# A change to a kernel

A Trainium2 kernel in raw Bass. Each change is traced through the code before it is run; then its result is given, and at the end why.

## The inputs

From the reference program:

~~~python
kernel_name = 'mk_decoder_postln_d1_seqx_r4_1db7b8'
~~~

The reference program's inputs, by name, type and shape:

~~~text
x: float32 [8, 512, 256]
ctx_1024: float32 [8, 512, 256]
L0_attn_Wq: float32 [256, 256]
L0_attn_Wkv: float32 [256, 512]
L0_attn_q_g: float32 [16]
L0_attn_q_b: float32 [16]
L0_attn_k_g: float32 [16]
L0_attn_k_b: float32 [16]
L0_attn_Wwin: float32 [256, 32]
L0_attn_bwin: float32 [32]
L0_attn_Wout: float32 [256, 256]
L0_ffn_router_w: float32 [8, 256]
L0_ffn_expert_w1: float32 [8, 1024, 256]
L0_ffn_expert_w2: float32 [8, 256, 1024]
~~~

## The kernel

This version passes the check below. Parts that the changes do not touch are left out, as marked.

~~~python
from contextlib import ExitStack
import concourse.bass as bass
from concourse import mybir
F32 = mybir.dt.float32
I32 = mybir.dt.int32
U32 = mybir.dt.uint32
BF16 = mybir.dt.bfloat16
F16 = mybir.dt.float16
ALU = mybir.AluOpType
ACT = mybir.ActivationFunctionType
AX = mybir.AxisListType
P = 128
B, L, E = 8, 512, 256
T = B * L
C = E // P
H, D = 16, 16
K = 17
R = K // 2
CHUNK = T // P
ROWS = CHUNK + 2 * R
GROUPS = 4
GROUP = CHUNK // GROUPS
PER = L // CHUNK
QKVW = 3 * E + 2 * H
EPS = 1e-5
SCALE = D ** -0.5
PENALTY = 1e4
W0 = (K + 1) // 2
WEIGHT_LOADS = 16 * (4 * C + 5 + 2)
QT = L // P
TILES = T // P
MASKED = 1e10
LOW = 10856
N_EXP, TOP, F = 8, 2, 1024
FB = F // P
EW = C * F
PIECES = CHUNK
PIECE = N_EXP * EW // PIECES
F32_BIAS, F32_MANT = 127, 23
TOP_BITS = 15
X_BITS = 11
SLOTS = TOP * T // P + N_EXP
EXP_BITS = N_EXP.bit_length() - 1
PART = TOP * T // P // 4
AT_IDENT = 0
AT_REACH = AT_IDENT + P
AT_MASK = AT_REACH + K
AT_BELOW = AT_MASK + P
AT_COUNT = AT_BELOW + P
AT_TILE = AT_COUNT + P
AT_ROW = AT_TILE + TOP * TILES
AT_SPILL = AT_ROW + 1
N_CONST = AT_SPILL + 1
def host_consts():
# ... lines 55 to 67 left out
    return np.ascontiguousarray(np.concatenate(parts, axis=1).astype(np.float32))
def steps(eng, n, body, peeled=2, start=0, unrolled=2):
    first = max(start, peeled)
    for t in range(start, first):
        body(t, t % 2, t // 2)
    if first < n:
        with eng.Fori(first // unrolled, n // unrolled) as i:
            for v in range(unrolled):
                body(unrolled * i + v, v % 2, unrolled // 2 * i + v // 2)
def quads(eng, n, body, peeled=4):
    for t in range(peeled):
        body(t, t % 4, t // 4)
    with eng.Fori(peeled // 4, n // 4) as i:
        for v in range(4):
            body(4 * i + v, v, i)
def past(t, k):
    return not isinstance(t, int) or t >= k
def group(ap, g):
    return ap[:, g * GROUP:(g + 1) * GROUP]
def row(ap, t):
    return ap[:, bass.ds(t, 1)]
def decoder_layer(nc, x, x_steps, ctx, ctx_t, Wq, Wkv, q_g, q_b, k_g, k_b, Wwin, bwin, Wout,
                  router_t, w1_t, w2_t, shape_consts, out):
    stack = ExitStack()
    with stack:
        def sb(name, shape, dt=F32):
            return stack.enter_context(nc.sbuf_tensor(name, shape, dt))
        def sem(name):
            return stack.enter_context(nc.semaphore(name))
        x1_dram = nc.dram_tensor("x1_dram", [T, E], F32, kind="Internal").ap()
# ... lines 98 to 100 left out
        arena = sb("arena", [P, LOW + (CHUNK + 2 * ROWS) * E])
# ... lines 102 to 105 left out
        def carve(region, start, *shape):
            n = 1
            for m in shape:
                n *= m
            names = " ".join("abcd"[:len(shape)])
            ap = region[:, start:start + n]
            if len(shape) > 1:
                ap = ap.rearrange(f"p ({names}) -> p {names}", **dict(zip("abcd", shape)))
            return ap
        def next_low(phase, *shape):
            start = low_used.get(phase, 0)
            n = 1
            for m in shape:
                n *= m
            low_used[phase] = start + n
            assert start + n <= LOW, (phase, start + n)
            return carve(low, start, *shape)
# ... lines 123 to 130 left out
        x2_dram = nc.dram_tensor("x2_dram", [T, E], F32, kind="Internal").ap()
# ... lines 132 to 152 left out
        slot_src = carve(mid, keep_at, SLOTS).bitcast(I32)
        slot_dst = carve(mid, keep_at + SLOTS, SLOTS).bitcast(I32)
# ... lines 155 to 171 left out
        slot_pair = carve(mid, rest_at, SLOTS).bitcast(I32)
# ... lines 173 to 178 left out
        sum_dram = nc.dram_tensor("sum_dram", [T + P, E], F32, kind="Internal").ap()
        sum_group = sum_dram[0:T, :].rearrange("(g l) e -> g l e", l=QT * P)
        out_group = out.rearrange("(g l) e -> g l e", l=QT * P)
        gate_dram = nc.dram_tensor("gate_dram", [TOP * T, 1], F32, kind="Internal").ap()
        w_f32 = carve(big, 0, N_EXP, 2, EW)
        arena16 = arena[:, :].bitcast(F16)
        w_low = arena16[:, 2 * LOW:2 * LOW + 4 * N_EXP * EW].rearrange("p (e k x) -> p e k x", k=2, x=2 * EW)
        w_high = arena16[:, 2 * LOW - EW:2 * LOW - EW + 4 * N_EXP * EW].rearrange("p (e k x) -> p e k x", k=2, x=2 * EW)
        w_parts = arena16[:, 2 * LOW - EW:2 * LOW - EW + 4 * N_EXP * EW].rearrange("p (e k x) -> p e k x", k=4, x=EW)
        scale_at = rest_at + 2 * TOP * TILES
        scale_bits = carve(mid, scale_at, 8).bitcast(I32)
        w_scale = carve(mid, scale_at, 8)
        w1_scale, w2_scale, up_scale, hid_scale, y_scale1, y_scale2 = (w_scale[:, k:k + 1] for k in range(6))
        w_exp = carve(mid, scale_at + 8, 2).bitcast(I32)
        assert scale_at + 10 <= 2 * K * E
        src_col = next_low("experts", 4, 1).bitcast(I32)
        dst_col = next_low("experts", 4, 1).bitcast(I32)
        pair_col = next_low("experts", 4, 1).bitcast(I32)
        gate_col = next_low("experts", 4, 1)
        rows = next_low("experts", 4, E)
        rows_hi = next_low("experts", 2, E // 2).bitcast(F16)
        rows_lo = next_low("experts", 2, E // 2).bitcast(F16)
        hid = next_low("experts", 2, F)
        hid_hi = next_low("experts", 2, F // 2).bitcast(F16)
        hid_lo = next_low("experts", 2, F // 2).bitcast(F16)
        y_side = next_low("experts", 2, E)
        y_rows = next_low("experts", 4, E)
        assert low_used["experts"] <= LOW - EW // 2
        sum3 = next_low("end", 2, QT, E)
        out_rows = next_low("end", 2, QT, E)
        stats3 = next_low("end", 2, QT, 6)
        mean3 = next_low("end", 2, QT)
        rstd3 = next_low("end", 2, QT)
        q_all = carve(big, 0, CHUNK, E)
        k_all = carve(big, CHUNK * E, ROWS, E)
        v_all = carve(big, (CHUNK + ROWS) * E, ROWS, E)
        qk_prod = mid[:, 0:K * E]
        av_prod = [carve(mid, K * E, W0, E), carve(mid, (K + W0) * E, K - W0, E)]
        act_qk = carve(mid, 0, 2, 2 * E)
        cen_qk = carve(mid, 4 * E, 2, 2 * E)
        sq_qk = carve(mid, 8 * E, 2, 2 * E)
        head_var = carve(mid, 12 * E, CHUNK, 2 * H)
# ... lines 221 to 249 left out
        psum = stack.enter_context(nc.psum_tensor("psum", [P, 8, 512], F32))
# ... lines 251 to 288 left out
        moment_step = sem("moment_step")
# ... lines 290 to 294 left out
        prob_made = sem("prob_made")
        head_mean_summed = sem("head_mean_summed")
        silu_y_made = sem("silu_y_made")
        res_summed = sem("res_summed")
        qk_multiplied = sem("qk_multiplied")
        qk_summed = sem("qk_summed")
        penalised = sem("penalised")
        peak_found = sem("peak_found")
        total_found = sem("total_found")
        pool_waited = sem("pool_waited")
        dve_waited = sem("dve_waited")
        normed2 = sem("normed2")
        stats2_done = sem("stats2_done")
        stats3_done = sem("stats3_done")
        slot_hits = sem("slot_hits")
        slot_tiles = sem("slot_tiles")
        x1t_done = sem("x1t_done")
        tok_copied = sem("tok_copied")
        s_done = sem("s_done")
# ... lines 314 to 351 left out
        spot_int = sem("spot_int")
        spot_parts = sem("spot_parts")
        spot_back = sem("spot_back")
        rows_marked = sem("rows_marked")
        slots_marked = sem("slots_marked")
        table_done = sem("table_done")
        slot_step = sem("slot_step")
        routed = sem("routed")
        past_made = sem("past_made")
        src_copied = sem("src_copied")
        dst_copied = sem("dst_copied")
        rows_t_done = sem("rows_t_done")
        rows_high = sem("rows_high")
        rows_low = sem("rows_low")
        up_done = sem("up_done")
        gelu_done = sem("gelu_done")
        hid_high = sem("hid_high")
        hid_low = sem("hid_low")
        down_done = sem("down_done")
        y_copied = sem("y_copied")
        y_beside = sem("y_beside")
        gates_turned = sem("gates_turned")
        gates_copied = sem("gates_copied")
        f_tables_stored = sem("f_tables_stored")
        pair_copied = sem("pair_copied")
        gate_loaded = [sem("gate_loaded0"), sem("gate_loaded1"), sem("gate_loaded2"), sem("gate_loaded3")]
        out_ready = sem("out_ready")
        shift3_made = sem("shift3_made")
        x1_loaded = [sem("x1_loaded0"), sem("x1_loaded1")]
        ctx_loaded = [sem("ctx_loaded0"), sem("ctx_loaded1")]
        out_stored = [sem("out_stored0"), sem("out_stored1")]
        rows_loaded = [sem("rows_loaded0"), sem("rows_loaded1"), sem("rows_loaded2"), sem("rows_loaded3")]
        x2_stored = [sem("x2_stored0"), sem("x2_stored1")]
        y_loaded = [sem("y_loaded0"), sem("y_loaded1")]
        y_added = sem("y_added")
        block = stack.enter_context(nc.Block())
        @block.sync
        def _(sp):
            sp.dma_start(consts[:, :], shape_consts).then_inc(weights_loaded, 16)
            for c in range(C):
                for w, a in ((Wq, 0), (Wkv, E), (Wwin, 3 * E)):
                    sp.dma_start(w_in[:, c, a:a + w.shape[1]], w[c * P:(c + 1) * P, :]).then_inc(weights_loaded, 16)
                sp.dma_start(w_out[:, c, :], Wout[c * P:(c + 1) * P, :]).then_inc(weights_loaded, 16)
# ... lines 395 to 399 left out
            def load_x_step(t, u, i):
                if past(t, 2):
                    sp.wait_ge(qkv_done, t - 1)
                src = x_steps[bass.ds(t, 1)].rearrange("a (c q) p -> q (a c) p", q=P)
                sp.dma_start(x_step[:, u], src).then_inc(x_step_loaded[u], 16)
# ... lines 405 to 407 left out
            for kv, left in ((v_all, False), (v_all, True), (k_all, False), (k_all, True)):
                if kv is k_all:
                    sp.wait_ge(k_ready, GROUPS if left else R // GROUP)
                for b in range(B):
                    a, z = b * PER, (b + 1) * PER
# ... lines 413 to 416 left out
            def load_x_res(t, u, i):
                if past(t, 1):
                    sp.wait_ge(w_squared, 2 * t)
                for k, w in enumerate((w1_t, w2_t)):
                    parts = w.rearrange("e r c -> (e r c)").rearrange("(n p x) -> n p x", p=P, x=PIECE)
                    sp.dma_start(w_piece[:, k, :], parts[bass.ds(t, 1)].rearrange("a p x -> p (a x)")).then_inc(w_piece_loaded, 16)
                if past(t, 2):
                    sp.wait_ge(res_kept, t - 1)
                sp.dma_start(x_res[:, u, :], x_chunk[:, bass.ds(t, 1), :].rearrange("p a e -> p (a e)")).then_inc(x_res_loaded[u], 16)
            steps(sp, CHUNK, load_x_res)
            for g in range(GROUPS):
# ... lines 428 to 433 left out
            def load_sequence(b, u, i):
# ... lines 435 to 440 left out
                else:
                    sp.wait_ge(x1_stored, 16 * GROUPS)
                sp.dma_start(x1_n[:, u], x1_seq[bass.ds(b, 1)].rearrange(rows_of, p=P)).then_inc(x1_loaded[u], 16)
                sp.dma_start(ctx_ts[:, u], ctx_t[bass.ds(b, 1)].rearrange("a (c p) l -> p (a c) l", p=P)).then_inc(ctx_loaded[u], 16)
                sp.dma_start(ctx_sb[:, u], ctx[bass.ds(b, 1)].rearrange(rows_of, p=P)).then_inc(ctx_loaded[u], 16)
                for k, (w, x) in enumerate(((w1_t, F), (w2_t, E))):
                    sp.dma_start(w_f32[:, bass.ds(b, 1), k, :].rearrange("p a (r x) -> p (a r) x", x=x),
                                 w[bass.ds(b, 1)].rearrange("a (r p) x -> p (a r) x", p=P)).then_inc(w_loaded, 16)
                if past(b, 1):
                    store_x2(b - 1, 1 - u)
            def store_x2(b, u):
                sp.wait_ge(x2_ready, QT * (b + 1))
                sp.dma_start(x2_seq[bass.ds(b, 1)].rearrange("a (t p) e -> p (a t) e", p=P),
                             x2[:, bass.ds(QT * b, QT), :]).then_inc(x2_stored[u], 16)
            steps(sp, B, load_sequence)
            store_x2(B - 1, 1)
            for u in (0, 1):
                sp.wait_ge(x2_stored[u], 16 * (B // 2))
            sp.dma_start(sum_dram[0:T, :].rearrange("(p s) e -> p (s e)", p=P),
                         x2_dram.rearrange("(p s) e -> p (s e)", p=P)).then_inc(f_tables_stored, 16)
            sp.dma_start(sum_dram[T:T + P, :], x2_dram[0:P, :]).then_inc(f_tables_stored, 16)
            sp.wait_ge(gates_copied, 1)
            sp.dma_start(gate_dram.rearrange("(j p) a -> j (p a)", p=P),
                         gates_t[0:TOP * TILES, :]).then_inc(f_tables_stored, 16)
            def load_sums(g, u, i):
                if past(g, 2):
                    sp.wait_ge(out_ready, QT * (g - 1))
                sp.dma_start(sum3[:, u], sum_group[bass.ds(g, 1)].rearrange(
                    "a (p t) e -> p (a t) e", p=P)).then_inc(y_loaded[u], 16)
            sp.wait_ge(y_added, 16 * SLOTS)
            steps(sp, TILES // QT, load_sums)
            for u in (0, 1):
                sp.wait_ge(out_stored[u], 16 * (TILES // QT // 2))
        @block.tensor
        def _(pe):
            pe.wait_ge(weights_loaded, WEIGHT_LOADS)
            pe.wait_ge(fills_made, 2)
            def project(t, u, i):
                pe.wait_ge(x_step_loaded[u], 16 * i + 16)
                if past(t, 2):
# ... lines 481 to 512 left out
            def transpose_x1(u, c):
                for t in range(QT):
                    last = nc.tensor.transpose(psum[:, 4 + c, t * P:(t + 1) * P], x1_n[:, u, t, c * P:(c + 1) * P], ident)
                last.then_inc(x1t_done, 1)
# ... lines 517 to 557 left out
            def transpose_x2(b, b_u):
                pe.wait_ge(normed2, QT * (b + 1))
                for c in range(C):
                    for t in range(QT):
                        last = nc.tensor.transpose(psum[:, 6 + c, t * P:(t + 1) * P],
                                                   x1_n[:, b_u, t, c * P:(c + 1) * P], ident)
                last.then_inc(x2t_done, 1)
            def route(b):
                pe.wait_ge(x2t_copied, b + 1)
                for t in range(QT):
                    for c in range(C):
                        last = nc.tensor.matmul(psum[:, 7, t * N_EXP:(t + 1) * N_EXP], x2_t[:, c, t * P:(t + 1) * P],
                                                router_w[:, c, :], start=(c == 0), stop=(c == C - 1))
                last.then_inc(router_done, 1)
# ... lines 572 to 597 left out
            def block_of(w, e, k, at, n):
                return w[:, bass.ds(e, 1), k, at:at + n].rearrange("p a n -> p (a n)")
            def transpose_rows(s, v, i):
                pe.wait_ge(rows_loaded[v], 16 * i + 16)
                for c in range(C):
                    last = nc.tensor.transpose(psum[:, v % 2, c * P:(c + 1) * P], rows[:, v, c * P:(c + 1) * P], ident)
                last.then_inc(rows_t_done, 1)
            def up(u, e, j):
                dst = psum[:, 2 + 2 * u + j // 4, j % 4 * P:(j % 4 + 1) * P]
                for k, (w, x) in enumerate(((w_high, rows_hi), (w_high, rows_lo), (w_low, rows_hi))):
                    for c in range(C):
                        last = nc.tensor.matmul(dst, block_of(w, e, 0, c * F + j * P, P), x[:, u, c * P:(c + 1) * P],
                                                start=(k == 0 and c == 0), stop=(k == 2 and c == C - 1))
                return last
            def down(u, e, j):
                both = w_parts[:, bass.ds(e, 1), 2:4, j * E:(j + 1) * E].rearrange("p a k n -> p (a k) n")
                high = w_parts[:, bass.ds(e, 1), 2:3, j * E:(j + 1) * E].rearrange("p a k n -> p (a k) n")
                nc.tensor.matmul(psum[:, 6 + u, :], hid_hi[:, u, j * P:(j + 1) * P], both, start=(j == 0), stop=False,
                                 skip_group_check=True)
                return nc.tensor.matmul(psum[:, 6 + u, E:2 * E], hid_lo[:, u, j * P:(j + 1) * P], high, start=False,
                                        stop=(j == FB - 1), skip_group_check=True)
# ... lines 619 to 634 left out
            def expert(word, at):
                pair, second = divmod(at, 2)
                return (word >> (EXP_BITS * (second - 2 * pair))) & (N_EXP - 1)
            def load_word(i):
                return pe.value_load(slot_word[0:1, bass.ds(i, 1)], min_val=0, max_val=N_EXP ** 8 - 1)
            def four_lots(i):
                word = load_word(2 * i + 1)
                for v in range(4):
                    s, u = 4 * i + v, v % 2
                    transpose_rows(s, v, i)
                    products(s, u, expert(word, v - 3) if past(s, 1) else None, expert(word, v - 5) if past(s, 3) else None)
# ... lines 646 to 654 left out
        def _(act):
            def square(t, u):
                act.wait_ge(centred, t + 1)
                if past(t, 2):
                    act.wait_ge(var_done, t - 1)
                nc.scalar.activation(sq_qk[:, u, :], cen_qk[:, u, :], ACT.Square).then_inc(squared, 1)
            def silu(t, u, i):
                act.wait_ge(qkv_done, t + 1)
                if past(t, 2):
                    act.wait_ge(centred, t - 1)
                nc.scalar.activation(act_qk[:, u, :], psum[:, u, :], ACT.Silu)
                nc.scalar.activation(row(v_all, t + R), psum[:, 2 + u:3 + u, 0:E], ACT.Silu)
                nc.scalar.activation(row(win, t), psum[:, 2 + u:3 + u, E:E + 2 * H], ACT.Silu).then_inc(silu_done, 1)
                if past(t, 1):
                    square(t - 1, 1 - u)
            def head_roots(g):
                act.wait_ge(var_eps, g + 1)
                nc.scalar.activation(group(head_rstd, g), group(head_var, g), ACT.Sqrt).then_inc(root_done, 1)
# ... lines 673 to 696 left out
            def window(t, u, i):
                act.wait_ge(score_ready, t + 1)
                nc.scalar.activation(score[:, u, :], score[:, u, :], ACT.Exp, scale=SCALE).then_inc(exp_done, 1)
                if past(t, 2):
                    mixed_out(t - 2, u)
                if past(t, 3):
                    keep(t - 3, 1 - u)
                square_weights(t, u, i)
            def square_weights(t, u, i):
                act.wait_ge(w_piece_loaded, 32 * t + 32)
                for k in range(2):
                    nc.scalar.activation(w_piece[:, k, :], w_piece[:, k, :], ACT.Square,
                                         accum_out=w_squares[:, k, bass.ds(t, 1)]).then_inc(w_squared, 1)
            def keep(t, u):
                act.wait_ge(res_done, t + 1)
                nc.scalar.activation(row(q_all, t), x_res[:, u:u + 1, :], ACT.Copy)
                nc.scalar.activation(row(stats, t), bn6[:, u:u + 1, :], ACT.Copy).then_inc(res_kept, 1)
            def norm1(g):
                act.wait_ge(norm1_shift, g + 1)
                for t in range(g * GROUP, (g + 1) * GROUP):
                    nc.scalar.activation(q_all[:, t, :], q_all[:, t, :], ACT.Identity, bias=mean1[:, t:t + 1],
                                         scale=rstd1[:, t:t + 1]).then_inc(x1_ready, 1)
            for g in range(GROUPS):
                steps(act, (g + 1) * GROUP, window, 6, g * GROUP)
# ... lines 721 to 728 left out
            def copy_x1t(b):
                for c in range(C):
                    act.wait_ge(x1t_done, 2 * b + c + 1)
                    if past(b, 2):
                        act.wait_ge(router_done, b - 1)
                    nc.scalar.activation(x1_t[:, c, :], psum[:, 4 + c, :], ACT.Copy).then_inc(tok_copied, 1)
# ... lines 735 to 737 left out
                def exp(t):
                    act.wait_ge(peak_ready, 2 * b + t // (QT // 2) + 1)
                    if t >= 2:
                        act.wait_ge(pt_done, QT * b + t - 1)
                    elif past(b, 1):
                        act.wait_ge(pt_done, QT * b + t - 1)
                    nc.scalar.activation(probs[:, t % 2, 0:(t + 1) * P], psum[:, t, 0:(t + 1) * P], ACT.Exp,
                                         bias=bias2[:, u, t:t + 1], scale=1.0 / E ** 0.5,
                                         accum_out=row_sum[:, u, t:t + 1]).then_inc(exp2_done, 1)
                def copy(t):
                    act.wait_ge(pt_done, QT * b + t + 1)
                    if t < 2 and past(b, 1):
                        act.wait_ge(router_done, b)
                    if t >= 2:
                        act.wait_ge(av_done, QT * b + t - 1)
                    elif past(b, 1):
                        act.wait_ge(av_done, QT * b + t - 1)
                    nc.scalar.activation(probs_t[:, t % 2, 0:t + 1, :], psum[:, 4 + t % 2, 0:(t + 1) * P].rearrange(
                        "p (k n) -> p k n", n=P), ACT.Copy).then_inc(pt_copied, 1)
# ... lines 757 to 771 left out
            def high_part(e, k):
                act.wait_ge(w_multiplied, 2 * e + k + 1)
                if k or past(e, 1):
                    act.wait_ge(w_low_made, 2 * e + k)
                nc.scalar.activation(w_high[:, bass.ds(e, 1), k, 0:EW], w_f32[:, bass.ds(e, 1), k, :],
                                     ACT.Copy).then_inc(w_high_made, 1)
            def keep_x2(b, u):
                act.wait_ge(normed2, QT * (b + 1))
                nc.scalar.activation(x2[:, bass.ds(QT * b, QT), :], x1_n[:, u], ACT.Copy).then_inc(x2_ready, QT)
            def x2_transposed(b):
                act.wait_ge(x2t_done, b + 1)
                nc.scalar.activation(x2_t[:, :, :], psum[:, 6:8, :], ACT.Copy).then_inc(x2t_copied, 1)
# ... lines 784 to 794 left out
            nc.scalar.activation(top_v[:, 1, :], top_v[:, 1, :], ACT.Exp).then_inc(gap_exp, 1)
            def lot(s, v, i):
                u = v % 2
                act.wait_ge(rows_t_done, s + 1)
                nc.scalar.activation(rows_hi[:, u, :], psum[:, u, 0:E], ACT.Copy, scale=2.0 ** X_BITS).then_inc(rows_high, 1)
                if past(s, 3):
                    result_beside(s - 3, (v + 1) % 4, i if v == 3 else i - 1)
                if past(s, 1):
                    gelu(s - 1, 1 - u)
            def result_beside(s, v, i):
                u = v % 2
                act.wait_ge(down_done, s + 1)
                act.wait_ge(gate_loaded[v], 16 * i + 16)
                if past(s, 2):
                    act.wait_ge(y_copied, s - 1)
                nc.scalar.activation(y_side[:, u, :], psum[:, 6 + u, E:2 * E], ACT.Identity,
                                     scale=gate_col[:, v, :]).then_inc(y_beside, 1)
            def gelu(s, u):
                act.wait_ge(up_done, s + 1)
                if past(s, 2):
                    act.wait_ge(hid_low, s - 1)
                nc.scalar.activation(hid[:, u, :].rearrange("p (h f) -> p h f", h=2), psum[:, 2 + 2 * u:4 + 2 * u, :], ACT.Gelu,
                                     scale=up_scale).then_inc(gelu_done, 1)
            for i in range(TOP * TILES // PART):
                act.wait_ge(slot_tiles, i + 1)
                nc.scalar.activation(is_slot[:, i * PART:(i + 1) * PART, SLOTS:], is_slot[:, i * PART:(i + 1) * PART, SLOTS:],
                                     ACT.Copy, scale=consts[:, AT_ROW:AT_ROW + 1]).then_inc(slots_marked, 1)
            act.wait_ge(gates_turned, 1)
            nc.scalar.activation(gates_t[0:TOP * TILES, :], psum[0:TOP * TILES, 3, 0:P], ACT.Copy).then_inc(gates_copied, 1)
            act.wait_ge(routed, 1)
            quads(act, SLOTS, lot, 8)
            result_beside(SLOTS - 3, 1, SLOTS // 4 - 1)
            gelu(SLOTS - 1, 1)
            result_beside(SLOTS - 2, 2, SLOTS // 4 - 1)
            result_beside(SLOTS - 1, 3, SLOTS // 4 - 1)
            def norm3(g, u, i):
                if past(g, 2):
                    act.wait_ge(out_stored[u], 16 * i)
                act.wait_ge(shift3_made, g + 1)
                for t in range(QT):
                    nc.scalar.activation(out_rows[:, u, t, :], sum3[:, u, t, :], ACT.Identity, bias=mean3[:, u, t:t + 1],
                                         scale=rstd3[:, u, t:t + 1]).then_inc(out_ready, 1)
                act.wait_ge(out_ready, QT * (g + 1))
                act.dma_start(out_group[bass.ds(g, 1)].rearrange("a (p t) e -> p (a t) e", p=P),
                              out_rows[:, u]).then_inc(out_stored[u], 16)
            steps(act, TILES // QT, norm3)
        @block.gpsimd
        def _(pool):
            def done(ins, signal, count):
                ins.then_inc(signal, 1)
                pool.wait_ge(signal, count)
            nc.gpsimd.memset(k_all[:, 0:R, :], 0.0).then_inc(halo_zeroed, 1)
            nc.gpsimd.memset(k_all[:, R + CHUNK:ROWS, :], 0.0).then_inc(halo_zeroed, 1)
            nc.gpsimd.memset(v_all[:, 0:R, :], 0.0).then_inc(halo_zeroed, 1)
            nc.gpsimd.memset(v_all[:, R + CHUNK:ROWS, :], 0.0).then_inc(halo_zeroed, 1)
            nc.gpsimd.memset(ones_pp[:, :], 1.0).then_inc(fills_made, 1)
            nc.gpsimd.memset(minus_half[:, :], -0.5).then_inc(fills_made, 1)
            pool.wait_ge(fills_made, 2)
            def gain_qk(t, u, i):
                pool.wait_ge(centred, t + 1)
                for m, dst in enumerate((row(q_all, t), row(k_all, t + R))):
                    heads = cen_qk[:, u, m * E:(m + 1) * E].rearrange("p (h d) -> p h d", d=D)
                    nc.gpsimd.tensor_tensor(dst.rearrange("p a (h d) -> p (a h) d", d=D), heads,
                                            gains[:, m:m + 1, :].to_broadcast([P, H, D]), ALU.mult).then_inc(gained, 1)
            pool.wait_ge(weights_loaded, WEIGHT_LOADS)
            def finish_queries(g):
                pool.wait_ge(gained, 2 * GROUP * (g + 1))
                pool.wait_ge(rstd_heads, g + 1)
                part = group(q_all, g).rearrange("p s (h d) -> p s h d", d=D)
                scale = group(head_rstd, g)[:, :, 0:H].unsqueeze(3)
                done(nc.gpsimd.tensor_tensor(part, part, scale.to_broadcast([P, GROUP, H, D]), ALU.mult), q_scaled, g + 1)
                part = group(q_all, g).rearrange("p s (h d) -> p (s h) d", d=D)
                nc.gpsimd.tensor_tensor(part, part, biases[:, 0:1, :].to_broadcast([P, GROUP * H, D]), ALU.add).then_inc(q_ready, 1)
            for g in range(GROUPS):
                steps(pool, (g + 1) * GROUP, gain_qk, 2, g * GROUP)
# ... lines 870 to 885 left out
            def silu(t, u):
                pool.wait_ge(y_parts, t + 1)
                nc.gpsimd.tensor_tensor(tanh_y[:, u, :], tanh_y[:, u, :], y_sb[:, u, :], ALU.mult).then_inc(silu_y_made, 1)
            def window(t, u, i):
                pool.wait_ge(peak_found, t + 1)
                scores = score[:, u, :].rearrange("p (w h) -> p w h", h=H)
                nc.gpsimd.tensor_tensor(scores, scores, peak[:, u, :].unsqueeze(1).to_broadcast([P, K, H]),
                                        ALU.subtract).then_inc(score_ready, 1)
                if past(t, 1):
                    weigh_values(t - 1, 1 - u)
                if past(t, 2):
                    silu(t - 2, u)
            def root(var, n, count):
                pool.wait_ge(var_made, count)
                nc.gpsimd.tensor_tensor(var, var, minus_half[:, 0:n], ALU.pow).then_inc(rstd_ready, 1)
            for g in range(GROUPS):
                steps(pool, (g + 1) * GROUP, window, 6, g * GROUP)
# ... lines 903 to 908 left out
            def low_part(e, k):
                pool.wait_ge(w_high_made, 2 * e + k + 1)
                nc.gpsimd.tensor_tensor(w_low[:, bass.ds(e, 1), k, 0:EW], w_f32[:, bass.ds(e, 1), k, :],
                                        w_high[:, bass.ds(e, 1), k, 0:EW], ALU.subtract).then_inc(w_low_made, 1)
            def attend(b, u, i):
                if past(b, 2):
                    low_part(b - 2, 1)
                if past(b, 1):
                    low_part(b - 1, 0)
                root(rstd2[:, u, :], QT, GROUPS + b + 1)
# ... lines 919 to 922 left out
            for i in range(TOP * TILES // PART):
                pool.wait_ge(slot_hits, i + 1)
                pairs = slice(i * PART, (i + 1) * PART)
                nc.gpsimd.tensor_tensor(is_slot[:, pairs, 0:SLOTS], is_slot[:, pairs, SLOTS:],
                                        consts[:, AT_TILE + i * PART:AT_TILE + (i + 1) * PART].unsqueeze(2)
                                        .to_broadcast([P, PART, SLOTS]), ALU.mult).then_inc(slot_tiles, 1)
            pool.wait_ge(routed, 1)
            for u in (0, 1):
                pool.wait_ge(x2_stored[u], 16 * (B // 2))
            def lot(s, v, i):
                if past(s, 4):
                    pool.wait_ge(rows_t_done, s - 3)
                nc.gpsimd.tensor_copy(src_col[:, v, :], slot_src[:, bass.ds(s, 1)]).then_inc(src_copied, 1)
                pool.wait_ge(src_copied, s + 1).then_inc(pool_waited, 1)
                nc.gpsimd.indirect_dma_start(rows[:, v, :], None, x2_dram, bass.IndirectOffsetOnAxis(src_col[:, v, :], 0)
                                             ).then_inc(rows_loaded[v], 16)
                if past(s, 8):
                    send(s - 8, v)
                if past(s, 4):
                    fetch_gates(s - 4, v, i - 1)
            def fetch_gates(s, v, i):
                if past(s, 4):
                    pool.wait_ge(y_copied, s - 3)
                    pool.wait_ge(gate_loaded[v], 16 * i)
                else:
                    pool.wait_ge(f_tables_stored, 48)
                nc.gpsimd.tensor_copy(pair_col[:, v, :], slot_pair[:, bass.ds(s, 1)]).then_inc(pair_copied, 1)
                pool.wait_ge(pair_copied, s + 1).then_inc(pool_waited, 1)
                nc.gpsimd.indirect_dma_start(gate_col[:, v, :], None, gate_dram, bass.IndirectOffsetOnAxis(pair_col[:, v, :], 0)
                                             ).then_inc(gate_loaded[v], 16)
            def send(s, v):
                pool.wait_ge(y_copied, s + 1)
                if past(s, 1):
                    pool.wait_ge(y_added, 16 * s)
                nc.gpsimd.tensor_copy(dst_col[:, v, :], slot_dst[:, bass.ds(s, 1)]).then_inc(dst_copied, 1)
                pool.wait_ge(dst_copied, s + 1).then_inc(pool_waited, 1)
                nc.gpsimd.indirect_dma_start(sum_dram, bass.IndirectOffsetOnAxis(dst_col[:, v, :], 0), y_rows[:, v, :], None,
                                             compute_op=ALU.add).then_inc(y_added, 16)
            quads(pool, SLOTS, lot, 12)
            for s in range(SLOTS - 8, SLOTS):
                send(s, s % 4)
                if s < SLOTS - 4:
                    fetch_gates(s + 4, s % 4, s // 4 + 1)
            steps(pool, TILES // QT, lambda g, u, i: root(rstd3[:, u, :], QT, GROUPS + B + g + 1))
        @block.vector
        def _(dve):
            def done(ins, signal, count):
                ins.then_inc(signal, 1)
                dve.wait_ge(signal, count)
            def moments(st, mean, var, count):
                done(nc.vector.tensor_tensor(mean, st[:, :, 1], st[:, :, 4], ALU.subtract), moment_step, 4 * count + 1)
                done(nc.vector.tensor_tensor(var, mean, mean, ALU.mult), moment_step, 4 * count + 2)
                nc.vector.tensor_tensor(mean, st[:, :, 1], st[:, :, 4], ALU.add).then_inc(mean_added, 1)
                done(nc.vector.tensor_scalar(var, var, 0.25, EPS, ALU.mult, ALU.add), moment_step, 4 * count + 3)
                done(nc.vector.scalar_tensor_tensor(var, st[:, :, 2], 1.0 / E, var, ALU.mult, ALU.add), moment_step, 4 * count + 4)
                dve.wait_ge(mean_added, count + 1)
                nc.vector.tensor_scalar(mean, mean, 0.5, None, ALU.mult)
                nc.vector.scalar_tensor_tensor(var, st[:, :, 5], 1.0 / E, var, ALU.mult, ALU.add).then_inc(var_made, 1)
            def variance(t, u):
                dve.wait_ge(squared, t + 1).then_inc(dve_waited, 1)
                nc.vector.tensor_reduce(row(head_var, t).rearrange("p a x -> p (a x)"),
                                        sq_qk[:, u, :].rearrange("p (x d) -> p x d", d=D),
                                        op=ALU.add, axis=AX.X).then_inc(var_done, 1)
            def centre(t, u, i):
                dve.wait_ge(silu_done, t + 1)
                heads = act_qk[:, u, :].rearrange("p (x d) -> p x d", d=D)
                done(nc.vector.tensor_reduce(head_sum[:, u, :], heads, op=ALU.add, axis=AX.X), head_mean_summed, t + 1)
                if past(t, 2):
                    dve.wait_ge(gained, 2 * t - 2)
                nc.vector.scalar_tensor_tensor(cen_qk[:, u, :].rearrange("p (x d) -> p x d", d=D),
                                               head_sum[:, u, :].unsqueeze(2).to_broadcast([P, 2 * H, D]), -1.0 / D, heads,
                                               ALU.mult, ALU.add).then_inc(centred, 1)
                if past(t, 1):
                    variance(t - 1, 1 - u)
# ... lines 997 to 1025 left out
            for half in range(2):
# ... lines 1027 to 1030 left out
                dve.wait_ge(gate_args, (half + 1) * (R + 1)).then_inc(gate_arg, 1)
            dve.wait_ge(q_ready, GROUPS)
            dve.wait_ge(gate_done, 1)
            def window(t, u, i):
                queries = row(q_all, t).to_broadcast([P, K, E])
                nc.vector.tensor_tensor(qk_prod[:, :].rearrange("p (w c) -> p w c", c=E), queries,
                                        k_all[:, bass.ds(t, K), :], ALU.mult).then_inc(qk_multiplied, 1)
                if past(t, 1):
                    sum_up(t - 1, 1 - u)
# ... lines 1040 to 1060 left out
            def sum_up(t, u):
                dve.wait_ge(exp_done, t + 1)
                nc.vector.tensor_reduce(total[:, u, :], score[:, u, :].rearrange("p (w h) -> p h w", h=H), op=ALU.add,
                                        axis=AX.X).then_inc(total_found, 1)
            def invert(t, u):
                dve.wait_ge(total_found, t + 1)
                nc.vector.reciprocal(inv_total[:, u, :], total[:, u, :]).then_inc(inv_ready, 1)
            def add_x(t, u, i):
                dve.wait_ge(silu_y_made, t + 1)
                dve.wait_ge(x_res_loaded[u], 16 * i + 16)
                nc.vector.tensor_tensor(x_res[:, u, :], x_res[:, u, :], tanh_y[:, u, :], ALU.add).then_inc(res_summed, 1)
            def take_stats(t, u):
                dve.wait_ge(res_summed, t + 1)
                if past(t, 2):
                    dve.wait_ge(res_kept, t - 1)
                nc.vector.bn_stats(bn6[:, u, :], x_res[:, u, :]).then_inc(res_done, 1)
            def group_moments(g):
                part = slice(g * GROUP, (g + 1) * GROUP)
                dve.wait_ge(res_kept, (g + 1) * GROUP)
                moments(stats[:, part], mean1[:, part], rstd1[:, part], g)
            def group_shift(g):
                part = slice(g * GROUP, (g + 1) * GROUP)
                dve.wait_ge(rstd_ready, g + 1)
                nc.vector.scalar_tensor_tensor(mean1[:, part], mean1[:, part], -1.0, rstd1[:, part], ALU.mult,
                                               ALU.mult).then_inc(norm1_shift, 1)
# ... lines 1086 to 1120 left out
                def mask(t):
                    dve.wait_ge(s_done, QT * b + t + 1)
                    diag = psum[:, t, t * P:(t + 1) * P]
                    nc.vector.tensor_tensor(diag, diag, consts[:, AT_MASK:AT_MASK + P], ALU.add).then_inc(masked, 1)
                def find_peak(t):
                    dve.wait_ge(masked, QT * b + t + 1)
                    nc.vector.tensor_reduce(top_peak[:, u, t:t + 1], psum[:, t, 0:(t + 1) * P], op=ALU.max,
                                            axis=AX.X).then_inc(peak_found2, 1)
                def scale_peaks(half):
                    part = slice(half * QT // 2, (half + 1) * QT // 2)
                    dve.wait_ge(peak_found2, QT * b + part.stop)
                    nc.vector.tensor_scalar(bias2[:, u, part], top_peak[:, u, part], -1.0 / E ** 0.5, None,
                                            ALU.mult).then_inc(peak_ready, 1)
# ... lines 1134 to 1158 left out
            def scale_weights(b):
                dve.wait_ge(w_scaled, 1)
                dve.wait_ge(w_loaded, 32 * b + 32)
                for k in range(2):
                    matrix = w_f32[:, bass.ds(b, 1), k, :].rearrange("p a x -> p (a x)")
                    nc.vector.tensor_scalar(matrix, matrix, w_scale[:, k:k + 1], None, ALU.mult).then_inc(w_multiplied, 1)
            def norm2(b, u):
                dve.wait_ge(rstd_ready, GROUPS + b + 1)
                for t in range(QT):
                    nc.vector.tensor_scalar(x1_n[:, u, t, :], x1_n[:, u, t, :], mean2[:, u, t:t + 1], rstd2[:, u, t:t + 1],
                                            ALU.subtract, ALU.mult).then_inc(normed2, 1)
# ... lines 1170 to 1208 left out
            def lots_done(ins):
                nonlocal n_lots
                n_lots += 1
                done(ins, lots_step, n_lots)
# ... lines 1213 to 1268 left out
            def slot_done(ins):
                nonlocal n_slot
                n_slot += 1
                done(ins, slot_step, n_slot)
# ... lines 1273 to 1279 left out
            nc.vector.scalar_tensor_tensor(slot_dst, slot_f[:, 2, :], consts[:, AT_SPILL:AT_SPILL + 1], slot_src, ALU.mult,
                                           ALU.add).then_inc(routed, 1)
            def lot(s, v, i):
                u = v % 2
                dve.wait_ge(rows_high, s + 1)
                nc.vector.scalar_tensor_tensor(rows_lo[:, u, :], psum[:, u, 0:E], 2.0 ** X_BITS, rows_hi[:, u, :], ALU.mult,
                                               ALU.subtract).then_inc(rows_low, 1)
                if past(s, 3):
                    result_out(s - 3, (v + 1) % 4, i if v == 3 else i - 1)
                if past(s, 1):
                    split_hidden(s - 1, 1 - u)
            def split_hidden(s, u):
                dve.wait_ge(gelu_done, s + 1)
                if past(s, 2):
                    dve.wait_ge(down_done, s - 1)
                done(nc.vector.tensor_scalar(hid_hi[:, u, :], hid[:, u, :], hid_scale, None, ALU.mult), hid_high, s + 1)
                nc.vector.scalar_tensor_tensor(hid_lo[:, u, :], hid[:, u, :], hid_scale, hid_hi[:, u, :], ALU.mult,
                                               ALU.subtract).then_inc(hid_low, 1)
            def result_out(s, v, i):
                dve.wait_ge(down_done, s + 1)
                if past(s, 4):
                    dve.wait_ge(y_added, 16 * (s - 3))
                dve.wait_ge(gate_loaded[v], 16 * i + 16)
                dve.wait_ge(y_beside, s + 1)
                nc.vector.scalar_tensor_tensor(y_rows[:, v, :], psum[:, 6 + v % 2, 0:E], gate_col[:, v, :], y_side[:, v % 2, :],
                                               ALU.mult, ALU.add).then_inc(y_copied, 1)
            dve.wait_ge(routed, 1)
            quads(dve, SLOTS, lot, 8)
            result_out(SLOTS - 3, 1, SLOTS // 4 - 1)
            split_hidden(SLOTS - 1, 1)
            result_out(SLOTS - 2, 2, SLOTS // 4 - 1)
            result_out(SLOTS - 1, 3, SLOTS // 4 - 1)
            def finish(g, u, i):
                dve.wait_ge(y_loaded[u], 16 * i + 16)
                if past(g, 1):
                    shift3(g - 1, 1 - u)
                for t in range(QT):
                    nc.vector.bn_stats(stats3[:, u, t, :], sum3[:, u, t, :]).then_inc(stats3_done, 1)
                dve.wait_ge(stats3_done, QT * (g + 1))
                moments(stats3[:, u], mean3[:, u, :], rstd3[:, u, :], GROUPS + B + g)
            def shift3(g, u):
                dve.wait_ge(rstd_ready, GROUPS + B + g + 1)
                nc.vector.scalar_tensor_tensor(mean3[:, u, :], mean3[:, u, :], -1.0, rstd3[:, u, :], ALU.mult,
                                               ALU.mult).then_inc(shift3_made, 1)
            steps(dve, TILES // QT, finish)
            shift3(TILES // QT - 1, 1)
def kernel(x, ctx_1024, L0_attn_Wq, L0_attn_Wkv, L0_attn_q_g, L0_attn_q_b, L0_attn_k_g, L0_attn_k_b, L0_attn_Wwin,
           L0_attn_bwin, L0_attn_Wout, L0_ffn_router_w, L0_ffn_expert_w1, L0_ffn_expert_w2):
    import numpy as np
    import concourse.bacc as bacc
    from concourse.bass_utils import run_bass_kernel_spmd
    laid = np.ascontiguousarray
    tokens = np.asarray(x).reshape(T, E)
    ctx = np.asarray(ctx_1024)
    arrays = {
        "x": laid(tokens),
        "x_steps": laid(tokens.reshape(P, CHUNK, E).transpose(1, 2, 0)),
        "ctx": laid(ctx),
        "ctx_t": laid(ctx.transpose(0, 2, 1)),
        "Wq": laid(L0_attn_Wq), "Wkv": laid(L0_attn_Wkv),
        "q_g": laid(L0_attn_q_g), "q_b": laid(L0_attn_q_b), "k_g": laid(L0_attn_k_g), "k_b": laid(L0_attn_k_b),
        "Wwin": laid(L0_attn_Wwin), "bwin": laid(L0_attn_bwin), "Wout": laid(L0_attn_Wout),
        "router_t": laid(np.asarray(L0_ffn_router_w).T),
        "w1_t": laid(np.asarray(L0_ffn_expert_w1).transpose(0, 2, 1)),
        "w2_t": laid(np.asarray(L0_ffn_expert_w2).transpose(0, 2, 1)),
        "shape_consts": host_consts(),
    }
    nc = bacc.Bacc("TRN2", target_bir_lowering=False, num_devices=1)
    aps = {n: nc.dram_tensor(n, a.shape, mybir.dt.from_np(a.dtype), kind="ExternalInput").ap() for n, a in arrays.items()}
    out = nc.dram_tensor("out", (T, E), F32, kind="ExternalOutput").ap()
    decoder_layer(nc, out=out, **aps)
    got = run_bass_kernel_spmd(nc, [arrays], core_ids=[0])
    return got.results[0]["out"].reshape(B, L, E)
~~~

## The check

Each version is built for the chip and then run in the instruction-level simulator with its race detector on. The run must end, and the outputs must be finite and agree with the reference within bounds. A version can fail by a data race, a semaphore race, a deadlock, NaN or inf, wrong values, a read of memory that it has not written, or a refusal by the build. The simulator fills memory that was never written with NaN and refuses most reads of bytes that still belong to an earlier tile.

## Change 1, to the kernel above

~~~diff
--- before.py
+++ after.py
@@ -191,9 +191,6 @@
         w1_scale, w2_scale, up_scale, hid_scale, y_scale1, y_scale2 = (w_scale[:, k:k + 1] for k in range(6))
         w_exp = carve(mid, scale_at + 8, 2).bitcast(I32)
         assert scale_at + 10 <= 2 * K * E
-        src_col = next_low("experts", 4, 1).bitcast(I32)
-        dst_col = next_low("experts", 4, 1).bitcast(I32)
-        pair_col = next_low("experts", 4, 1).bitcast(I32)
         gate_col = next_low("experts", 4, 1)
         rows = next_low("experts", 4, E)
         rows_hi = next_low("experts", 2, E // 2).bitcast(F16)
@@ -204,11 +201,11 @@
         y_side = next_low("experts", 2, E)
         y_rows = next_low("experts", 4, E)
         assert low_used["experts"] <= LOW - EW // 2
-        sum3 = next_low("end", 2, QT, E)
+        sum3 = next_low("end", 4, QT, E)
         out_rows = next_low("end", 2, QT, E)
         stats3 = next_low("end", 2, QT, 6)
-        mean3 = next_low("end", 2, QT)
-        rstd3 = next_low("end", 2, QT)
+        mean3 = next_low("end", 4, QT)
+        rstd3 = next_low("end", 4, QT)
         q_all = carve(big, 0, CHUNK, E)
         k_all = carve(big, CHUNK * E, ROWS, E)
         v_all = carve(big, (CHUNK + ROWS) * E, ROWS, E)
@@ -301,7 +298,6 @@
         penalised = sem("penalised")
         peak_found = sem("peak_found")
         total_found = sem("total_found")
-        pool_waited = sem("pool_waited")
         dve_waited = sem("dve_waited")
         normed2 = sem("normed2")
         stats2_done = sem("stats2_done")
@@ -358,8 +354,6 @@
         slot_step = sem("slot_step")
         routed = sem("routed")
         past_made = sem("past_made")
-        src_copied = sem("src_copied")
-        dst_copied = sem("dst_copied")
         rows_t_done = sem("rows_t_done")
         rows_high = sem("rows_high")
         rows_low = sem("rows_low")
@@ -373,7 +367,6 @@
         gates_turned = sem("gates_turned")
         gates_copied = sem("gates_copied")
         f_tables_stored = sem("f_tables_stored")
-        pair_copied = sem("pair_copied")
         gate_loaded = [sem("gate_loaded0"), sem("gate_loaded1"), sem("gate_loaded2"), sem("gate_loaded3")]
         out_ready = sem("out_ready")
         shift3_made = sem("shift3_made")
@@ -382,7 +375,7 @@
         out_stored = [sem("out_stored0"), sem("out_stored1")]
         rows_loaded = [sem("rows_loaded0"), sem("rows_loaded1"), sem("rows_loaded2"), sem("rows_loaded3")]
         x2_stored = [sem("x2_stored0"), sem("x2_stored1")]
-        y_loaded = [sem("y_loaded0"), sem("y_loaded1")]
+        y_loaded = [sem(f"y_loaded{v}") for v in range(4)]
         y_added = sem("y_added")
         block = stack.enter_context(nc.Block())
         @block.sync
@@ -462,13 +455,13 @@
             sp.wait_ge(gates_copied, 1)
             sp.dma_start(gate_dram.rearrange("(j p) a -> j (p a)", p=P),
                          gates_t[0:TOP * TILES, :]).then_inc(f_tables_stored, 16)
-            def load_sums(g, u, i):
-                if past(g, 2):
-                    sp.wait_ge(out_ready, QT * (g - 1))
-                sp.dma_start(sum3[:, u], sum_group[bass.ds(g, 1)].rearrange(
-                    "a (p t) e -> p (a t) e", p=P)).then_inc(y_loaded[u], 16)
+            def load_sums(g, v):
+                if g >= 4:
+                    sp.wait_ge(out_ready, QT * (g - 3))
+                sp.dma_start(sum3[:, v], sum_group[g].rearrange("(p t) e -> p t e", p=P)).then_inc(y_loaded[v], 16)
             sp.wait_ge(y_added, 16 * SLOTS)
-            steps(sp, TILES // QT, load_sums)
+            for g in range(TILES // QT):
+                load_sums(g, g % 4)
             for u in (0, 1):
                 sp.wait_ge(out_stored[u], 16 * (TILES // QT // 2))
         @block.tensor
@@ -827,17 +820,18 @@
             gelu(SLOTS - 1, 1)
             result_beside(SLOTS - 2, 2, SLOTS // 4 - 1)
             result_beside(SLOTS - 1, 3, SLOTS // 4 - 1)
-            def norm3(g, u, i):
-                if past(g, 2):
-                    act.wait_ge(out_stored[u], 16 * i)
+            def norm3(g, u, v):
+                if g >= 2:
+                    act.wait_ge(out_stored[u], 16 * (g // 2))
                 act.wait_ge(shift3_made, g + 1)
                 for t in range(QT):
-                    nc.scalar.activation(out_rows[:, u, t, :], sum3[:, u, t, :], ACT.Identity, bias=mean3[:, u, t:t + 1],
-                                         scale=rstd3[:, u, t:t + 1]).then_inc(out_ready, 1)
+                    nc.scalar.activation(out_rows[:, u, t, :], sum3[:, v, t, :], ACT.Identity, bias=mean3[:, v, t:t + 1],
+                                         scale=rstd3[:, v, t:t + 1]).then_inc(out_ready, 1)
                 act.wait_ge(out_ready, QT * (g + 1))
-                act.dma_start(out_group[bass.ds(g, 1)].rearrange("a (p t) e -> p (a t) e", p=P),
+                act.dma_start(out_group[g].rearrange("(p t) e -> p t e", p=P),
                               out_rows[:, u]).then_inc(out_stored[u], 16)
-            steps(act, TILES // QT, norm3)
+            for g in range(TILES // QT):
+                norm3(g, g % 2, g % 4)
         @block.gpsimd
         def _(pool):
             def done(ins, signal, count):
@@ -929,41 +923,33 @@
             pool.wait_ge(routed, 1)
             for u in (0, 1):
                 pool.wait_ge(x2_stored[u], 16 * (B // 2))
-            def lot(s, v, i):
-                if past(s, 4):
+            def fetch_rows(s, v):
+                if s >= 4:
                     pool.wait_ge(rows_t_done, s - 3)
-                nc.gpsimd.tensor_copy(src_col[:, v, :], slot_src[:, bass.ds(s, 1)]).then_inc(src_copied, 1)
-                pool.wait_ge(src_copied, s + 1).then_inc(pool_waited, 1)
-                nc.gpsimd.indirect_dma_start(rows[:, v, :], None, x2_dram, bass.IndirectOffsetOnAxis(src_col[:, v, :], 0)
+                nc.gpsimd.indirect_dma_start(rows[:, v, :], None, x2_dram, bass.IndirectOffsetOnAxis(slot_src[:, s:s + 1], 0)
                                              ).then_inc(rows_loaded[v], 16)
-                if past(s, 8):
-                    send(s - 8, v)
-                if past(s, 4):
-                    fetch_gates(s - 4, v, i - 1)
-            def fetch_gates(s, v, i):
-                if past(s, 4):
+            def fetch_gates(s, v):
+                if s >= 4:
                     pool.wait_ge(y_copied, s - 3)
-                    pool.wait_ge(gate_loaded[v], 16 * i)
                 else:
                     pool.wait_ge(f_tables_stored, 48)
-                nc.gpsimd.tensor_copy(pair_col[:, v, :], slot_pair[:, bass.ds(s, 1)]).then_inc(pair_copied, 1)
-                pool.wait_ge(pair_copied, s + 1).then_inc(pool_waited, 1)
-                nc.gpsimd.indirect_dma_start(gate_col[:, v, :], None, gate_dram, bass.IndirectOffsetOnAxis(pair_col[:, v, :], 0)
+                nc.gpsimd.indirect_dma_start(gate_col[:, v, :], None, gate_dram, bass.IndirectOffsetOnAxis(slot_pair[:, s:s + 1], 0)
                                              ).then_inc(gate_loaded[v], 16)
             def send(s, v):
                 pool.wait_ge(y_copied, s + 1)
-                if past(s, 1):
+                if s:
                     pool.wait_ge(y_added, 16 * s)
-                nc.gpsimd.tensor_copy(dst_col[:, v, :], slot_dst[:, bass.ds(s, 1)]).then_inc(dst_copied, 1)
-                pool.wait_ge(dst_copied, s + 1).then_inc(pool_waited, 1)
-                nc.gpsimd.indirect_dma_start(sum_dram, bass.IndirectOffsetOnAxis(dst_col[:, v, :], 0), y_rows[:, v, :], None,
+                nc.gpsimd.indirect_dma_start(sum_dram, bass.IndirectOffsetOnAxis(slot_dst[:, s:s + 1], 0), y_rows[:, v, :], None,
                                              compute_op=ALU.add).then_inc(y_added, 16)
-            quads(pool, SLOTS, lot, 12)
-            for s in range(SLOTS - 8, SLOTS):
-                send(s, s % 4)
-                if s < SLOTS - 4:
-                    fetch_gates(s + 4, s % 4, s // 4 + 1)
-            steps(pool, TILES // QT, lambda g, u, i: root(rstd3[:, u, :], QT, GROUPS + B + g + 1))
+            for s in range(SLOTS + 8):
+                if s < SLOTS:
+                    fetch_rows(s, s % 4)
+                if s >= 8:
+                    send(s - 8, s % 4)
+                if 4 <= s < SLOTS + 4:
+                    fetch_gates(s - 4, s % 4)
+            for g in range(TILES // QT):
+                root(rstd3[:, g % 4, :], QT, GROUPS + B + g + 1)
         @block.vector
         def _(dve):
             def done(ins, signal, count):
@@ -1309,20 +1295,23 @@
             split_hidden(SLOTS - 1, 1)
             result_out(SLOTS - 2, 2, SLOTS // 4 - 1)
             result_out(SLOTS - 1, 3, SLOTS // 4 - 1)
-            def finish(g, u, i):
-                dve.wait_ge(y_loaded[u], 16 * i + 16)
-                if past(g, 1):
-                    shift3(g - 1, 1 - u)
+            def finish(g, u, v):
+                dve.wait_ge(y_loaded[v], 16 * (g // 4) + 16)
+                if g:
+                    shift3(g - 1, (g - 1) % 4)
                 for t in range(QT):
-                    nc.vector.bn_stats(stats3[:, u, t, :], sum3[:, u, t, :]).then_inc(stats3_done, 1)
+                    nc.vector.bn_stats(stats3[:, u, t, :], sum3[:, v, t, :]).then_inc(stats3_done, 1)
                 dve.wait_ge(stats3_done, QT * (g + 1))
-                moments(stats3[:, u], mean3[:, u, :], rstd3[:, u, :], GROUPS + B + g)
-            def shift3(g, u):
+                if g >= 4:
+                    dve.wait_ge(out_ready, QT * (g - 3))
+                moments(stats3[:, u], mean3[:, v, :], rstd3[:, v, :], GROUPS + B + g)
+            def shift3(g, v):
                 dve.wait_ge(rstd_ready, GROUPS + B + g + 1)
-                nc.vector.scalar_tensor_tensor(mean3[:, u, :], mean3[:, u, :], -1.0, rstd3[:, u, :], ALU.mult,
+                nc.vector.scalar_tensor_tensor(mean3[:, v, :], mean3[:, v, :], -1.0, rstd3[:, v, :], ALU.mult,
                                                ALU.mult).then_inc(shift3_made, 1)
-            steps(dve, TILES // QT, finish)
-            shift3(TILES // QT - 1, 1)
+            for g in range(TILES // QT):
+                finish(g, g % 2, g % 4)
+            shift3(TILES // QT - 1, (TILES // QT - 1) % 4)
 def kernel(x, ctx_1024, L0_attn_Wq, L0_attn_Wkv, L0_attn_q_g, L0_attn_q_b, L0_attn_k_g, L0_attn_k_b, L0_attn_Wwin,
            L0_attn_bwin, L0_attn_Wout, L0_ffn_router_w, L0_ffn_expert_w1, L0_ffn_expert_w2):
     import numpy as np
~~~

### Trace

1. The hunks in order.
- Carving: `src_col`, `dst_col`, `pair_col` go from the "experts" phase of `low`.
- "end" phase: `sum3`, `mean3`, `rstd3` go from 2 slots to 4; `out_rows` and `stats3` keep 2.
- Semaphores: `pool_waited`, `src_copied`, `dst_copied`, `pair_copied` go; `y_loaded` becomes four.
- Sync queue: `load_sums` is unrolled, slot `g % 4`, wait `QT * (g - 3)`, index `sum_group[g]`.
- Activation queue: `norm3` is unrolled, input slot `v`, output slot `u`, `out_group[g]`.
- Pool queue: `lot` becomes `fetch_rows`; offsets come straight from `slot_src`, `slot_pair`, `slot_dst`; the `gate_loaded` wait goes; one unrolled loop replaces `quads` and the tail; `root` takes `g % 4`.
- Vector queue: `finish` and `shift3` take `v`; a new wait on `out_ready` stands before `moments`.

2. Space. QT = 4, E = 256, F = 1024. "experts" now holds 4 + 1024 + 256 + 256 + 2048 + 1024 + 1024 + 512 + 1024 = 7172 words, below LOW - EW // 2 = 10856 - 1024 = 9832. "end" holds 4096 + 2048 + 48 + 16 + 16 = 6224 words, below 10856 and also below the 9832 where `w_high` starts. Both asserts hold.

3. The two phases share `low`, and the layouts moved. "experts" words: `gate_col` 0–4, `rows` 4–1028, `rows_hi` to 1284, `rows_lo` to 1540, `hid` to 3588, `hid_hi` to 4612, `hid_lo` to 5636, `y_side` to 6148, `y_rows` to 7172. "end" words: `sum3` 0–4096, `out_rows` to 6144, `stats3` to 6192, `mean3` to 6208, `rstd3` to 6224. Is a newly covered buffer still in use when "end" writes begin?
- Four loads are now issued at once, so words up to 4096 are hit early, a part of `hid_hi` included. They stand behind `sp.wait_ge(y_added, 16 * SLOTS)`. Each send waited on `y_copied`, and `result_out` waited on `down_done`, `gate_loaded` and `y_beside`, so the matmuls reading `hid_hi` and `hid_lo` and the activations writing `y_side` are behind that wait.
- `stats3`, `mean3`, `rstd3` now lie over the tail of `y_side` and the start of `y_rows[0]`. The last DMA reading that slot is the send of s = 68. Vector writes `stats3` only after `y_loaded[v]`, hence after all 72 sends have landed. Pool's `rstd3` write follows `var_made`, which follows the same wait.
- `out_rows` over `hid_lo` is written after `shift3_made`, later still.
No overlap is unordered.

4. Rotation of `sum3`. TILES = 32, so there are 8 groups. g = 0..3 load slots 0..3 with no wait. g = 4 waits `out_ready >= 4`, so norm3(0) has read slot 0; g = 7 waits 16, so norm3(3) is complete. Vector's own read of slot 0 (`bn_stats` of g = 0) is behind `stats3_done`, then moments, `shift3_made` and norm3. Vector waits `y_loaded[v]` for 16 * (g // 4) + 16: 16 for g = 0..3, 32 for g = 4..7, with two loads per semaphore. Can the second load's increments meet the first wait? That load is issued only after norm3(g - 4), itself behind Vector's first wait. Each semaphore therefore has one load in flight.

5. `mean3` and `rstd3` have four slots. moments(4) writes slot 0, read by norm3(0). `dve.wait_ge(out_ready, QT * (g - 3))` requires 4 at g = 4 and 16 at g = 7. norm3(g - 4) needs shift3(g - 4), issued inside finish(g - 3), so the wait is on past work and makes no cycle. The final `shift3(7, 3)` matches slot 7 % 4, and `root` for g uses `g % 4`, the slot moments filled. Counts 12 + g + 1 for `var_made` and `rstd_ready` are as before.

6. `stats3` keeps 2 slots. bn_stats of g = 2 writes slot 0, last read by moments(0). finish(1) ran `shift3(0)`, waiting on `rstd_ready`, which follows `var_made`, set by the last instruction of moments(0) to read `stats3`. That closes the reuse.

7. `out_rows` and stores. For g = 2, `out_stored[0] >= 16 * 1`; for g = 7, `out_stored[1] >= 48`; the end wait is 16 * 4 = 64 for each. Four stores each arrive. `act.wait_ge(out_ready, QT * (g + 1))` still precedes the store.

8. Integer indexing: `sum_group[g]` is [512, 256], and `"(p t) e -> p t e"` with p = 128 gives [128, 4, 256], equal to `sum3[:, v]`. The replaced form maps the same rows. `out_group[g]` is the same shape.

9. Indirect offsets. `slot_src[:, s:s + 1]` is an int32 [128, 1] column, the shape of the former `src_col[:, v, :]`, also a column of a wider partition row. SLOTS = 72, so s runs to 71 and stays inside. Who writes these bytes? The Vector engine, before `routed`: `slot_dst` is the instruction raising it and reads `slot_src`. The writer of `slot_pair` is left out. `pool.wait_ge(routed, 1)` precedes every use. A DMA may read the column later than a copy would; is it overwritten? `slot_pair` ends at rest_at + 72, below `scale_at` = rest_at + 128, and the printed expert and end phases write only `low`, not `mid`. The lifetimes hold.

10. Removed waits on copies: with no Pool write to a column there is nothing for `src_copied`, `dst_copied` and `pair_copied` to order, and the column's reuse hazard goes with it. No printed line still names the four semaphores; whether a left-out one names `pool_waited` is unseen.

11. Removed `gate_loaded[v]` wait. fetch_gates(4) overwrites `gate_col[0]` after `y_copied >= 1`. result_out(0) raised that after waiting `gate_loaded[0] >= 16` and `y_beside >= 1`, and the activation read the same column before raising `y_beside`. So the earlier load has landed and both readers and both waits are past. At s = 71, `y_copied >= 68` covers s = 67 in slot 3. The Trainium skill's page on DMA warns that two DMAs in flight on one semaphore break such counts; this chain keeps one in flight per slot.

12. Rows and sends. fetch_rows(4) waits `rows_t_done >= 1`, so slot 0 is transposed. send(s) waits `y_copied >= s + 1` and `y_added >= 16 * s`, serialising the accumulates as the skill's DMA page requires for accumulating DMAs. send(0) follows fetch_gates(0), which waited `f_tables_stored` 48, so `sum_dram` is filled first.

13. Loop order by hand. s = 8: rows 8, send 0, gates 4. s = 40: rows 40, send 32, gates 36. s = 71: rows 71, send 63, gates 67. s = 72: send 64, gates 68. s = 75: send 67, gates 71. s = 79: send 71. The old tail sent 64 and fetched 68 in the same order. send(0) needs result_out(0), run in Vector lot 3, whose rows were fetched at s = 3 and whose gate was fetched at s = 4. The slot `s % 4` equals `(s - 8) % 4`. No cycle appears.

14. Weighing. The riskiest new access is the DMA reading offsets in place from `slot_src`, `slot_pair`, `slot_dst`; `pool.wait_ge(routed, 1)` closes it. Next is `gate_col` reuse, closed by `pool.wait_ge(y_copied, s - 3)`. Residual doubt is the left-out lines. The forecast is that the version passes.

Verdict before the run: it passes the check (chance of passing: 90 in 100).

### Result

The version passed the check. It also gave the right result on a Trainium2 chip.

## Why change 1 passed

A near version failed with a data race:

~~~text
RaceCondition: Single-core race (core 0)
WRITE(arena) without proper synchronization with prior op READ(arena) which is Activation instruction #782, but this WRITE is only synchronized with Activation instructions through #781.
Prior Instruction I-6532 : ACT Activation wait:S[shift3_made]>=1 out=[dt.float32@arena_set+4096:[[43624, 128], [1, 256]]] in=[dt.float32@arena_set:[[43624, 128], [1, 256]], dt.float32@arena_set+6192:[[43624, 128], [1, 1]], dt.float32@arena_set+6200:[[43624, 128], [1, 1]], 0] func=ActivationFunctionType.Identity  update:S[out_ready]++1
[cut]
~~~

From that version to this one:

~~~diff
--- before.py
+++ after.py
@@ -205,6 +205,6 @@
         out_rows = next_low("end", 2, QT, E)
         stats3 = next_low("end", 2, QT, 6)
-        mean3 = next_low("end", 2, QT)
-        rstd3 = next_low("end", 2, QT)
+        mean3 = next_low("end", 4, QT)
+        rstd3 = next_low("end", 4, QT)
         q_all = carve(big, 0, CHUNK, E)
         k_all = carve(big, CHUNK * E, ROWS, E)
@@ -826,6 +826,6 @@
                 act.wait_ge(shift3_made, g + 1)
                 for t in range(QT):
-                    nc.scalar.activation(out_rows[:, u, t, :], sum3[:, v, t, :], ACT.Identity, bias=mean3[:, u, t:t + 1],
-                                         scale=rstd3[:, u, t:t + 1]).then_inc(out_ready, 1)
+                    nc.scalar.activation(out_rows[:, u, t, :], sum3[:, v, t, :], ACT.Identity, bias=mean3[:, v, t:t + 1],
+                                         scale=rstd3[:, v, t:t + 1]).then_inc(out_ready, 1)
                 act.wait_ge(out_ready, QT * (g + 1))
                 act.dma_start(out_group[g].rearrange("(p t) e -> p t e", p=P),
@@ -950,5 +950,5 @@
                     fetch_gates(s - 4, s % 4)
             for g in range(TILES // QT):
-                root(rstd3[:, g % 2, :], QT, GROUPS + B + g + 1)
+                root(rstd3[:, g % 4, :], QT, GROUPS + B + g + 1)
         @block.vector
         def _(dve):
@@ -1299,16 +1299,18 @@
                 dve.wait_ge(y_loaded[v], 16 * (g // 4) + 16)
                 if g:
-                    shift3(g - 1, 1 - u)
+                    shift3(g - 1, (g - 1) % 4)
                 for t in range(QT):
                     nc.vector.bn_stats(stats3[:, u, t, :], sum3[:, v, t, :]).then_inc(stats3_done, 1)
                 dve.wait_ge(stats3_done, QT * (g + 1))
-                moments(stats3[:, u], mean3[:, u, :], rstd3[:, u, :], GROUPS + B + g)
-            def shift3(g, u):
+                if g >= 4:
+                    dve.wait_ge(out_ready, QT * (g - 3))
+                moments(stats3[:, u], mean3[:, v, :], rstd3[:, v, :], GROUPS + B + g)
+            def shift3(g, v):
                 dve.wait_ge(rstd_ready, GROUPS + B + g + 1)
-                nc.vector.scalar_tensor_tensor(mean3[:, u, :], mean3[:, u, :], -1.0, rstd3[:, u, :], ALU.mult,
+                nc.vector.scalar_tensor_tensor(mean3[:, v, :], mean3[:, v, :], -1.0, rstd3[:, v, :], ALU.mult,
                                                ALU.mult).then_inc(shift3_made, 1)
             for g in range(TILES // QT):
                 finish(g, g % 2, g % 4)
-            shift3(TILES // QT - 1, 1)
+            shift3(TILES // QT - 1, (TILES // QT - 1) % 4)
 def kernel(x, ctx_1024, L0_attn_Wq, L0_attn_Wkv, L0_attn_q_g, L0_attn_q_b, L0_attn_k_g, L0_attn_k_b, L0_attn_Wwin,
            L0_attn_bwin, L0_attn_Wout, L0_ffn_router_w, L0_ffn_expert_w1, L0_ffn_expert_w2):
~~~

The place most easily broken is the reuse of `mean3` and `rstd3`. In the kernel before change 1 these had two slots. A load for group g waited `sp.wait_ge(out_ready, QT * (g - 1))`, so `y_loaded` for group g already implied that `norm3(g - 2)` had read its slot.

With four `sum3` slots, that load waits only for `norm3(g - 4)`. The near version kept two slots for the statistics, so `moments(2)` could write slot 0 while `norm3(0)` was reading it.

The message fits. I-6532 waits `S[shift3_made]>=1` and reads `sum3` at word 0 plus columns at +6192 and +6200, which are `mean3` and `rstd3` slot 0 in the two-slot layout. The writing instruction is cut off; it is likely the first subtract of `moments(2)`.

Now `mean3`, `rstd3` and `sum3` all rotate by `g % 4`. `moments(4)` is the first to reuse slot 0, behind `dve.wait_ge(out_ready, QT * (g - 3))`, a wait for 4, which is all four activations of `norm3(0)`. By the printed code, `y_loaded[0]` reaching 32 already implies this, because load 4 waits for the same count; so the four slots are the essential part. The deciding rule comes from the code and the message: a slot that another engine reads may be rewritten only once the writing engine is synchronized with its last reader, here by a wait.

The trace in hindsight. The forecast was right. Step 5 decided it: four slots, `moments(4)` against `norm3(0)`, and `out_ready` counts of 4 at g = 4 and 16 at g = 7. Step 4 gave the matching `sum3` order.

The sums 7172 and 6224 and the Pool order up to s = 79 recount correctly.

Step 14 ranked the in-place offset reads as riskiest. The near version's run shows that the statistics slots were the closer danger, and step 5 had closed it.

Step 9 rested partly on the left-out writer of `slot_pair`, and step 10 on unseen lines that might name `pool_waited`. The passing build and runs settle both for this version.

To carry over. When one buffer's rotation is deepened and the wait on its reload is loosened to match, check every other buffer whose reuse that wait was ordering indirectly. Here `mean3` and `rstd3` relied on the old load wait through `y_loaded`.
